# Pacing of the GpSimd indirect-DMA loops that build the seat map, look up the sources and gather the rows of x

A Trainium2 kernel in raw Bass, reviewed for correctness before it was run.

## The reference

~~~python
import numpy as np
import jax
import jax.numpy as jnp
def _softmax(x, axis=-1):
    return jax.nn.softmax(x, axis=axis)
def _gelu(x):
    return jax.nn.gelu(x, approximate=True)
def _silu(x):
    return jax.nn.silu(x)
def _sigmoid(x):
    return jax.nn.sigmoid(x)
def _layernorm(x, axis=-1, eps=1e-05):
    m = jnp.mean(x, axis=axis, keepdims=True)
    v = jnp.var(x, axis=axis, keepdims=True)
    return (x - m) / jnp.sqrt(v + eps)
def _scatter_add(tgt, idx, src, axis=0):
    return tgt.at[idx].add(src)
def _segment_sum(src, seg, n):
    return jax.ops.segment_sum(src, seg, n)
kernel_name = 'mk_gnn_preln_d4_gnn_r64_3d1b52'
def setup_inputs(seed: int=0):
    np.random.seed(seed)
    _w = jnp.asarray
    def _rec_inputs():
        import jax
        import jax.numpy as jnp
        _gk = jax.random.key(seed)
        x = -0.000202 + 1 * jax.random.normal(jax.random.fold_in(_gk, 1), (100000, 64), jnp.float32)
        src = jax.random.randint(jax.random.fold_in(_gk, 2), (50000,), 0, 100000, jnp.int32)
        dst = jax.random.randint(jax.random.fold_in(_gk, 3), (50000,), 0, 100000, jnp.int32)
        _o = jnp.argsort(dst, stable=True)
        src = src[_o]
        dst = dst[_o]
        edge_attr_64 = 7.68618e-05 + 1.00005 * jax.random.normal(jax.random.fold_in(_gk, 12), (50000, 64), jnp.float32)
        return (x, src, dst, edge_attr_64)
    x, src, dst, edge_attr_64 = _rec_inputs()
    def _L0_gnn_setup():
        import jax, jax.numpy as jnp
        import numpy as np
        N = 100000
        E = 25000
        C_IN = 64
        C_HID = 2 * C_IN
        C_OUT = 64
        def _sgconv(x, W, b, src, dst, n):
            loop = jnp.arange(n, dtype=src.dtype)
            s = jnp.concatenate([src, loop])
            d = jnp.concatenate([dst, loop])
            w = jnp.ones(s.shape[0], dtype=x.dtype)
            deg = jax.ops.segment_sum(w, d, num_segments=n)
            dinv = jnp.where(deg > 0, jax.lax.rsqrt(deg), 0.0)
            norm = dinv[s] * dinv[d]
            msgs = norm[:, None] * x[s]
            agg = jax.ops.segment_sum(msgs, d, num_segments=n)
            return agg @ W.T + b
        key = jax.random.key(seed)
        k1, k2, k3, k4, k5, k6, k7 = jax.random.split(key, 7)
        x = jax.random.normal(k1, (N, C_IN), dtype=jnp.float32)
        edge_index = jax.random.randint(k2, (2, E), 0, N, dtype=jnp.int64)
        lim3 = 1.0 / np.sqrt(C_IN)
        W3 = jax.random.uniform(k3, (C_HID, C_IN), jnp.float32, -lim3, lim3)
        b3 = jax.random.uniform(k4, (C_HID,), jnp.float32, -lim3, lim3)
        lim4 = 1.0 / np.sqrt(C_HID)
        W4 = jax.random.uniform(k5, (C_OUT, C_HID), jnp.float32, -lim4, lim4)
        b4 = jax.random.uniform(k6, (C_OUT,), jnp.float32, -lim4, lim4)
        return {'x': x, 'edge_index': edge_index, 'W3': W3, 'b3': b3, 'W4': W4, 'b4': b4}
    _L0_gnn_all = _L0_gnn_setup()
    _L0_gnn_in = {k: v for k, v in _L0_gnn_all.items() if k in ('W3', 'b3', 'W4', 'b4')}
    del _L0_gnn_all
    def _L1_gnn_setup():
        import jax, jax.numpy as jnp
        import numpy as np
        N_NODES = 100000
        N_EDGES = 15625
        D_IN = 64
        D_OUT = 64
        key = jax.random.key(seed)
        k_x, k_ei, k_ea, k_w, k_b = jax.random.split(key, 5)
        x = jax.random.normal(k_x, (N_NODES, D_IN), dtype=jnp.float32)
        edge_index = jax.random.randint(k_ei, (2, N_EDGES), 0, N_NODES, dtype=jnp.int64)
        edge_attr = jax.random.normal(k_ea, (N_EDGES, D_IN), dtype=jnp.float32)
        bound = 1.0 / np.sqrt(D_IN)
        W = jax.random.uniform(k_w, (D_OUT, D_IN), dtype=jnp.float32, minval=-bound, maxval=bound)
        b = jax.random.uniform(k_b, (D_OUT,), dtype=jnp.float32, minval=-bound, maxval=bound)
        eps = jnp.zeros((), dtype=jnp.float32)
        return {'x': x, 'edge_index': edge_index, 'edge_attr': edge_attr, 'W': W, 'b': b, 'eps': eps}
    _L1_gnn_all = _L1_gnn_setup()
    _L1_gnn_in = {k: v for k, v in _L1_gnn_all.items() if k in ('W', 'b', 'eps')}
    del _L1_gnn_all
    def _L2_gnn_setup():
        import jax, jax.numpy as jnp
        import numpy as np
        N, E, D, K = (50000, 12500, 64, 8)
        ALPHA = 0.1
        def _edge_softmax(e, dst, n):
            m = jax.ops.segment_max(e, dst, num_segments=n)
            a = jnp.exp(e - m[dst])
            s = jax.ops.segment_sum(a, dst, num_segments=n)
            return a / s[dst]
        key = jax.random.key(seed)
        ks = jax.random.split(key, 4)
        x = jax.random.normal(ks[0], (N, D), dtype=jnp.float32)
        src = jax.random.randint(ks[1], (E,), 0, N, dtype=jnp.int32)
        dst = jax.random.randint(ks[2], (E,), 0, N, dtype=jnp.int32)
        attn_w = jax.random.normal(ks[3], (1, 2 * D), dtype=jnp.float32) * np.float32(1.0 / np.sqrt(2 * D))
        temp = np.asarray(ALPHA * (1.0 - ALPHA) ** np.arange(K + 1), dtype=np.float32)
        temp[-1] = np.float32((1.0 - ALPHA) ** K)
        return {'x': x, 'attn_w': attn_w, 'temp': jnp.asarray(temp), 'src': src, 'dst': dst}
    _L2_gnn_all = _L2_gnn_setup()
    _L2_gnn_in = {k: v for k, v in _L2_gnn_all.items() if k in ('attn_w', 'temp')}
    del _L2_gnn_all
    def _L3_gnn_setup():
        import jax, jax.numpy as jnp
        import numpy as np
        import math
        K = 10
        BETA = 2.0
        N_NODES = 100000
        N_EDGES = 15625
        HIDDEN = 64
        key = jax.random.key(seed)
        k1, k2, k3 = jax.random.split(key, 3)
        feat = jax.random.normal(k1, (N_NODES, HIDDEN), dtype=jnp.float32)
        src = jax.random.randint(k2, (N_EDGES,), 0, N_NODES, dtype=jnp.int64)
        dst = jax.random.randint(k3, (N_EDGES,), 0, N_NODES, dtype=jnp.int64)
        return {'feat': feat, 'src': src, 'dst': dst}
    _L3_gnn_all = _L3_gnn_setup()
    _L3_gnn_in = {k: v for k, v in _L3_gnn_all.items() if k in ()}
    del _L3_gnn_all
    return {'x': x, 'src': src, 'dst': dst, 'edge_attr_64': edge_attr_64, 'L0_gnn_W3': _L0_gnn_in['W3'], 'L0_gnn_b3': _L0_gnn_in['b3'], 'L0_gnn_W4': _L0_gnn_in['W4'], 'L0_gnn_b4': _L0_gnn_in['b4'], 'L1_gnn_W': _L1_gnn_in['W'], 'L1_gnn_b': _L1_gnn_in['b'], 'L1_gnn_eps': _L1_gnn_in['eps'], 'L2_gnn_attn_w': _L2_gnn_in['attn_w'], 'L2_gnn_temp': _L2_gnn_in['temp']}
def reference(x, src, dst, edge_attr_64, L0_gnn_W3, L0_gnn_b3, L0_gnn_W4, L0_gnn_b4, L1_gnn_W, L1_gnn_b, L1_gnn_eps, L2_gnn_attn_w, L2_gnn_temp):
    import jax
    import jax.numpy as jnp
    def _L0_gnn_ref(x, edge_index, W3, b3, W4, b4):
        import jax, jax.numpy as jnp
        import numpy as np
        N = 100000
        E = 25000
        C_IN = 64
        C_HID = 2 * C_IN
        C_OUT = 64
        def _sgconv(x, W, b, src, dst, n):
            loop = jnp.arange(n, dtype=src.dtype)
            s = jnp.concatenate([src, loop])
            d = jnp.concatenate([dst, loop])
            w = jnp.ones(s.shape[0], dtype=x.dtype)
            deg = jax.ops.segment_sum(w, d, num_segments=n)
            dinv = jnp.where(deg > 0, jax.lax.rsqrt(deg), 0.0)
            norm = dinv[s] * dinv[d]
            msgs = norm[:, None] * x[s]
            agg = jax.ops.segment_sum(msgs, d, num_segments=n)
            return agg @ W.T + b
        src, dst = (edge_index[0], edge_index[1])
        n = x.shape[0]
        h = jax.nn.relu(_sgconv(x, W3, b3, src, dst, n))
        return _sgconv(h, W4, b4, src, dst, n)
    def _L1_gnn_ref(x, edge_index, edge_attr, W, b, eps):
        import jax, jax.numpy as jnp
        import numpy as np
        N_NODES = 100000
        N_EDGES = 15625
        D_IN = 64
        D_OUT = 64
        src = edge_index[0]
        dst = edge_index[1]
        msg = jax.nn.relu(x[src] + edge_attr)
        agg = jax.ops.segment_sum(msg, dst, num_segments=x.shape[0])
        h = (1.0 + eps) * x + agg
        out = h @ W.T + b
        return jax.nn.relu(out)
    def _L2_gnn_ref(x, attn_w, temp, src, dst):
        import jax, jax.numpy as jnp
        import numpy as np
        N, E, D, K = (50000, 12500, 64, 8)
        ALPHA = 0.1
        def _edge_softmax(e, dst, n):
            m = jax.ops.segment_max(e, dst, num_segments=n)
            a = jnp.exp(e - m[dst])
            s = jax.ops.segment_sum(a, dst, num_segments=n)
            return a / s[dst]
        n, d = x.shape
        w_src = attn_w[0, :d]
        w_dst = attn_w[0, d:]
        h = x
        th = x * temp[0]
        for k in range(K):
            s1 = h @ w_src
            s2 = h @ w_dst
            e = jax.nn.leaky_relu(s1[src] + s2[dst])
            a = _edge_softmax(e, dst, n)
            h = jax.ops.segment_sum(h[src] * a[:, None], dst, num_segments=n)
            th = th + h * temp[k + 1]
        return th
    def _L3_gnn_ref(feat, src, dst):
        import jax, jax.numpy as jnp
        import numpy as np
        import math
        K = 10
        BETA = 2.0
        N_NODES = 100000
        N_EDGES = 15625
        HIDDEN = 64
        n = feat.shape[0]
        ones_e = jnp.ones(src.shape, dtype=feat.dtype)
        out_deg = jax.ops.segment_sum(ones_e, src, num_segments=n)
        in_deg = jax.ops.segment_sum(ones_e, dst, num_segments=n)
        src_norm = jnp.maximum(out_deg, 1.0) ** (-0.5)
        dst_norm = jnp.maximum(in_deg, 1.0) ** (-0.5)
        logs = [math.log(BETA + i) for i in range(1, K + 2)]
        denom = sum(logs)
        w = [l / denom for l in logs]
        h = feat
        out = w[0] * feat
        for step in range(K):
            m = (h * src_norm[:, None])[src]
            h = jax.ops.segment_sum(m, dst, num_segments=n)
            h = h * dst_norm[:, None]
            out = out + w[step + 1] * h
        return out
    edge_index = jnp.stack([src, dst])
    h = jnp.maximum(_layernorm(x, axis=-1), 0.0)
    x = x + _L0_gnn_ref(h, edge_index, L0_gnn_W3, L0_gnn_b3, L0_gnn_W4, L0_gnn_b4)
    h = jnp.maximum(_layernorm(x, axis=-1), 0.0)
    x = x + _L1_gnn_ref(h, edge_index, edge_attr_64, L1_gnn_W, L1_gnn_b, L1_gnn_eps)
    h = jnp.maximum(_layernorm(x, axis=-1), 0.0)
    x = x + _L2_gnn_ref(h, L2_gnn_attn_w, L2_gnn_temp, src, dst)
    h = jnp.maximum(_layernorm(x, axis=-1), 0.0)
    x = x + _L3_gnn_ref(h, src, dst)
    return x
_drawn_inputs = setup_inputs
def setup_inputs(seed=0):
    import zlib
    import numpy as np
    out = dict(_drawn_inputs(seed))
    spreads = {}
    factors = {}
    for name, (base, spread) in spreads.items():
        noise = np.random.default_rng([zlib.crc32(name.encode()), seed]).standard_normal(out[name].shape)
        drawn = base * np.exp(spread * noise) if base else spread * noise
        out[name] = jnp.asarray(drawn.astype(out[name].dtype))
    for name, factor in factors.items():
        out[name] = (out[name] * factor).astype(out[name].dtype)
    return out
~~~

## The kernel before

This version passed the check below.

Parts that the change does not touch are left out, as marked.

~~~python
_N, _E, _D = 100000, 50000, 64
def _build(nc, x, src, dst, edge_attr, W3, b3, W4, b4, W1, b1, eps, attn_w, temp, out):
    import math
    from contextlib import ExitStack
    import concourse.bass as bass
    from concourse import mybir
    f32, f16, i32 = mybir.dt.float32, mybir.dt.float16, mybir.dt.int32
    ALU = mybir.AluOpType
    ACT = mybir.ActivationFunctionType
    AXX = mybir.AxisListType.X
    ds = bass.ds
    P = 128
    N, E, D = _N, _E, _D
    HID = W3.shape[0]
    CH = 14
    NCH = 28
    COLS = CH * NCH
    EP = P * COLS
    assert EP >= E and NCH % 2 == 0
    LASTP = E - (P - 1) * COLS
    assert 0 < LASTP <= COLS
    FC = COLS
    XC = COLS + 2
    AW = D + 3
    REG = EP + 1
    ZERO = EP
    TILE = P * CH
    NT = -(-N // TILE)
    assert NT % 2 == 0
    LOB = 800
    NHI = -(-N // LOB)
    PAD = 1 << 20
    BIG = 1 << 22
    NEG = -1e38
    LN_EPS = 1e-5
    LEAK = 0.01
# ... lines 37 to 41 left out
    with ctx:
        def sb(name, shape, dt=f32):
            return ctx.enter_context(nc.sbuf_tensor(name, shape, dt))
        def sem(name):
            return ctx.enter_context(nc.semaphore(name))
        def dram(name, shape, dt=f32):
            return nc.dram_tensor(name, shape, dt, kind="Internal").ap()
        KINDS = "abcde"
        NK = len(KINDS)
# ... lines 51 to 64 left out
        X = sb("X", [P, XC, D])
# ... lines 66 to 99 left out
        F_DST, F_SEAT, F_SEAT_W, F_TAB_W, F_OUT, F_TSEAT = range(6)
        WI = sb("WI", [1, 16], i32)
        WB = sb("WB", [P, 16])
# ... lines 103 to 128 left out
        G = sb("G", [P, 2, CH, AW])
# ... lines 130 to 133 left out
        SL = 2 * CH * D
        shared = sb("shared", [P, 2 * SL + 4 * P])
        assert CH * P == SL
        U = shared[0:HID, 0:SL].rearrange("p (h q n) -> p h q n", h=2, q=CH // 2)
        ea = shared[:, SL:2 * SL].rearrange("p (s j f) -> p s j f", s=2, j=CH)
        DT = shared[:, 2 * SL:2 * SL + 2 * P].rearrange("p (a b) -> p a b", a=2)
        ET = shared[:, 2 * SL + 2 * P:2 * SL + 4 * P].rearrange("p (a b) -> p a b", a=2)
# ... lines 141 to 157 left out
        FR = sb("FR", [P, 2, AW])
# ... lines 159 to 163 left out
        WP = sb("WP", [1, 16], i32)
# ... lines 165 to 167 left out
        TF = sb("TF", [P, P + 1])
        IT = sb("IT", [P, P])
        MF = sb("MF", [P, P + 1])
# ... lines 171 to 192 left out
        NHOT = 7
# ... lines 194 to 206 left out
        TR = ctx.enter_context(nc.psum_tensor("TR", [P, 1024], f32))
        HP = ctx.enter_context(nc.psum_tensor("HP", [P, 4, 512], f32))
        TR1 = ctx.enter_context(nc.psum_tensor("TR1", [P, 1024], f32))
        MI = HP[:, 3, :]
        HALF = LOB // 2
        HI = HP[:, 0:2, 0:HALF]
# ... lines 213 to 221 left out
        ends_ready = sem("ends_ready")
        seated = [sem("seated0"), sem("seated1")]
        map_loaded = sem("map_loaded")
        hot_ready = sem("hot_ready")
        hot_used = sem("hot_used")
        counts_made = sem("counts_made")
        look_stored = sem("look_stored")
        found_some = [sem("found_some0"), sem("found_some1")]
        found_all = sem("found_all")
        flags_ready = sem("flags_ready")
# ... lines 232 to 245 left out
        order_ready = sem("order_ready")
        x_gathered = [sem("x_gathered0"), sem("x_gathered1")]
        x_front = sem("x_front")
        gathered = [sem("gathered0"), sem("gathered1")]
# ... lines 250 to 314 left out
        FIRST = 1
# ... lines 316 to 331 left out
        TILES = [t * TILE for t in range(NT - 1)] + [N - TILE]
        TR_OF = [TR, TR1]
        HALF_CH = CH // 2
        PIECES = [[(0, CH)], [(0, HALF_CH), (HALF_CH, CH)]]
        PARTS = [(0, 5), (5, 10), (10, CH)]
        SPLIT = NCH - K3
        EARLY = CH * SPLIT
        DEAD = CH * K3
        assert SPLIT % 2 == 0 and K3 % 2 == 0 and len(dead_rows) == K3
        HEAD, MID, EDGES = 5, 8, 1
        TAIL = [8]
# ... lines 343 to 346 left out
        WIDE = HALF_CH
        wide_rows = [wide_block[:, n * WIDE * NK * D:(n + 1) * WIDE * NK * D].rearrange("p (j f) -> p j f", j=WIDE)
                     for n in (0, 1)]
        def staged_rows(k, c):
            at = KINDS.index(k) * D
            return staged[:, ds(c * CH, CH), at:at + D]
        LEVELS = 4
        DURING = [10, 4, 2, 1, 0, 2]
        PAIRS = NT // 2 - 1
        block = ctx.enter_context(nc.Block())
        @block.sync
        def _(sp):
            r_used = [Reached(sp, f"sp_used{s}", FIRST) for s in (0, 1)]
            r_xf = [Reached(sp, f"sp_xf{s}", FIRST) for s in (0, 1)]
            sp.dma_start(w3[:, 0, :], W3).then_inc(loaded, 16)
            sp.dma_start(w3[:, 1, :], W3).then_inc(loaded, 16)
            sp.dma_start(w4[:, :], W4).then_inc(loaded, 16)
            sp.dma_start(w1[:, 0, :], W1).then_inc(loaded, 16)
            sp.dma_start(w1[:, 1, :], W1).then_inc(loaded, 16)
            sp.dma_start(b3c[:, :], b3.unsqueeze(1)).then_inc(loaded, 16)
            for t, v in ((b4b, b4), (b1b, b1), (tempb, temp)):
                sp.dma_start(t[:, :], v.unsqueeze(0).to_broadcast([P, t.shape[1]])).then_inc(loaded, 16)
            sp.dma_start(eps1[:, :], eps.unsqueeze(0).to_broadcast([P, 1])).then_inc(loaded, 16)
            sp.dma_start(attn[:, :], attn_w.to_broadcast([P, 2 * D])).then_inc(loaded, 16)
            for h in (0, 1):
                for k in (0, 1):
                    sp.dma_start(attnT[h * D:(h + 1) * D, k:k + 1],
                                 attn_w[:, k * D:(k + 1) * D].rearrange("o f -> f o")).then_inc(loaded, 16)
            sp.wait_ge(cleared, 1)
            B = P - 1
            for t, v, sh in ((dst0, dst, 0), (next0, dst, 1), (src0, src, 0)):
                sp.dma_start(t[0:B, :], v[sh:sh + B * COLS].rearrange("(p j) -> p j", j=COLS))\
                    .then_inc(loaded, 16)
                sp.dma_start(t[B:P, 0:LASTP - sh], v[B * COLS + sh:E].unsqueeze(0)).then_inc(loaded, 16)
            sp.dma_start(prev0[0:1, 1:COLS], dst[0:COLS - 1].unsqueeze(0)).then_inc(loaded, 16)
            sp.dma_start(prev0[1:B, :], dst[COLS - 1:B * COLS - 1].rearrange("(p j) -> p j", j=COLS))\
                .then_inc(loaded, 16)
            sp.dma_start(prev0[B:P, 0:LASTP + 1], dst[B * COLS - 1:E].unsqueeze(0)).then_inc(loaded, 16)
            sp.wait_ge(map_cleared, 1)
            sp.dma_start(seatmap.rearrange("(p j) f -> p (j f)", p=NHI), smap[0:NHI, :]).then_inc(map_init, 16)
            sp.wait_ge(zeros_ready, 1)
            for t, z in ((even_d, ZERO), (alt_d, ZERO), (even_e, ZERO), (alt_e, ZERO)):
                sp.dma_start(t[z:z + 1, :], zrow[:, 0:t.shape[1]]).then_inc(zeros_stored, 16)
            def load_tiles(first, last):
                with sp.Fori(first, last) as i:
                    for s in (0, 1):
                        sp.wait_ge(x_free[s], r_xf[s].reg)
                        sp.sem_inc(sp_waited, 1)
                        r_xf[s].skip(1)
                        sp.dma_start(xin[:, s, :, :], nodes(x, (2 * i + s) * TILE)).then_inc(x_loaded[s], 16)
            load_tiles(0, NT // 2 - 1)
            for s in (0, 1):
                sp.wait_ge(x_free[s], r_xf[s].reg)
                sp.sem_inc(sp_waited, 1)
                r_xf[s].skip(1)
                sp.dma_start(xin[:, s, :, :], nodes(x, TILES[NT - 2 + s])).then_inc(x_loaded[s], 16)
            sp.wait_ge(widths_ready, 1)
            for n in range(5):
                sp.dma_start(widths[n], wc[:, n:n + 1]).then_inc(widths_stored, 16)
            sp.wait_ge(widths_stored, 80)
            sp.dma_start(IT[0:5, 0:P], widths.rearrange("c p o -> c (p o)")).then_inc(widths_loaded, 16)
            r_eg = [Reached(sp, f"sp_edges{s}") for s in (0, 1)]
            def store_edges(c, s):
                sp.wait_ge(edges_gathered[s], r_eg[s].more(16 * CH))
                sp.sem_inc(sp_waited, 1)
                sp.dma_start(seats(attr, 0, c), edge_slot[s]).then_inc(edges_stored[s], 16)
            sp.wait_ge(widest_ready, 1)
            sp.dma_start(widest, fr[0:5, 6:7]).then_inc(widest_stored, 16)
            sp.wait_ge(widest_stored, 16)
            sp.dma_start(WB[:, 2:7], widest.rearrange("a o -> o a").to_broadcast([P, 5])).then_inc(widest_loaded, 16)
            with sp.Fori(0, EDGES) as i:
                store_edges(2 * i + MID, 0)
                store_edges(2 * i + (MID + 1), 1)
            for s in (0, 1):
                sp.wait_ge(x_free[s], r_xf[s].reg)
                sp.sem_inc(sp_waited, 1)
                sp.wait_ge(out_stored[s], FIRST + 16 * NT // 2)
                sp.sem_inc(sp_waited, 1)
            r_fs = Reached(sp, "sp_fs")
            r_st = {k: Reached(sp, f"sp_stored_{k}", FIRST) for k in "bc"}
            r_raw = [Reached(sp, f"sp_raw{s}", FIRST) for s in (0, 1)]
            def load_staged(k, c, s):
                sp.wait_ge(raw_stored[s], r_raw[s].reg)
                sp.sem_inc(sp_waited, 1)
                r_raw[s].skip(16)
                sp.dma_start(G[:, s, :, 0:D], staged_rows(k, c)).then_inc(staged_loaded[s], 16)
            for n, k in enumerate("abc"):
                if k == "c":
                    sp.wait_ge(attr_stored[0], 16 * MID)
                    sp.wait_ge(attr_stored[1], 16 * MID)
                    sp.wait_ge(edges_stored[0], 16 * EDGES)
                    sp.wait_ge(edges_stored[1], 16 * EDGES)
                    sp.wait_ge(tail_stored[0], 16 * (sum(TAIL) // 2))
                    sp.wait_ge(tail_stored[1], 16 * (sum(TAIL) // 2))
                if k == "a":
                    sp.wait_ge(seats_stored["a"][0], FIRST + 16 * NCH // 2)
                    sp.wait_ge(seats_stored["a"][1], FIRST + 16 * NCH // 2)
                else:
                    sp.wait_ge(stored[k], r_st[k].more(16 * NCH))
                sp.sem_inc(sp_waited, 1)
                sp.wait_ge(f_stored, r_fs.more(16))
                sp.sem_inc(sp_waited, 1)
                def load_own(c, s, late=False):
                    sp.wait_ge(used[s], r_used[s].reg)
                    sp.sem_inc(sp_waited, 1)
                    r_used[s].skip(1)
                    sp.dma_start(own[:, s, :, :], seat_rows(k, c)).then_inc(own_loaded[s], 16)
                    if k == "c" and not late:
                        sp.dma_start(ea[:, s, :, :], seats(attr, 0, c)).then_inc(ea_loaded[s], 16)
                with sp.Fori(0, SPLIT // 2) as i:
                    for s in (0, 1):
                        load_own(2 * i + s, s)
                        r_raw[s].skip(16)
                if k == "a":
                    for m in range(K3):
                        for h in (0, 1):
                            sp.wait_ge(staged_some[h], 16 * WIDE * (m + 1))
                            at = m * CH + h * WIDE
                            sp.dma_start(staged[:, at:at + WIDE, :], wide_rows[h]).then_inc(staged_stored[h], 16)
                        load_own(SPLIT + m, m % 2)
                        for h in (0, 1):
                            sp.wait_ge(staged_stored[h], FIRST + 16 * (m + 1))
                        sp.wait_ge(staged_ready, m + 1)
                        load_staged(k, m, m % 2)
                else:
                    sp.wait_ge(staged_ready, K3 + n)
                    with sp.Fori(0, K3 // 2) as i:
                        for s in (0, 1):
                            load_own(2 * i + (SPLIT + s), s, True)
                            load_staged(k, 2 * i + s, s)
            for s in (0, 1):
                r_used[s].skip(SPLIT // 2)
                r_raw[s].skip(16 * (SPLIT // 2))
            sp.wait_ge(staged_ready, K3 + 3)
            with sp.Fori(0, K3 // 2) as i:
                for s in (0, 1):
                    sp.wait_ge(used[s], r_used[s].reg)
                    sp.sem_inc(sp_waited, 1)
                    r_used[s].skip(1)
                    load_staged("d", 2 * i + s, s)
                    sp.dma_start(own[:, s, :, :], staged_rows("d", 2 * i + s)).then_inc(staged_loaded[s], 16)
            sp.wait_ge(step_done, K2 + 1)
            for n in range(K3):
                sp.dma_start(dead_rows[n], staged_rows("e", n)).then_inc(dead_gathered, 16)
            for n in range(K3):
                sp.wait_ge(dead_ready, n + 1)
                sp.dma_start(seats(alt_e, 0, SPLIT + (n - 1) % K3), dead_rows[(n - 1) % K3]).then_inc(dead_stored, 16)
        @block.gpsimd
        def _(pool):
            r_step = Reached(pool, "pool_steps")
            r_used = [Reached(pool, f"pool_used{s}", FIRST) for s in (0, 1)]
            r_raw = [Reached(pool, f"pool_raw{s}", FIRST) for s in (0, 1)]
            r_lk = [Reached(pool, f"pool_lk{s}") for s in (0, 1)]
            r_fg = Reached(pool, "pool_fg")
            r_fr = Reached(pool, "pool_fr")
            r_fs = Reached(pool, "pool_fs")
            r_sd = Reached(pool, "pool_sd")
            zero = pool.alloc_register("pool_zero")
            bound = pool.alloc_register("pool_bound")
            pool.reg_mov(zero, 0)
            def last_row(table):
                pool.reg_add(bound, zero, table.shape[0] - 1)
            def gather(to, table, index, s):
                pool.indirect_dma_start(to, None, table, bass.IndirectOffsetOnAxis(ap=index, axis=0),
                                        bounds_check=bound, oob_is_err=False).then_inc(s, 16)
            def scatter(table, index, frm, s):
                pool.indirect_dma_start(table, bass.IndirectOffsetOnAxis(ap=index, axis=0), frm, None,
                                        bounds_check=bound, oob_is_err=False).then_inc(s, 16)
            pool.iota(placeI[:, :], pattern=[[1, COLS]], base=0, channel_multiplier=COLS).then_inc(pool_step, 1)
            pool.wait_ge(pool_step, r_step.more(1))
            pool.sem_inc(pool_waited, 1)
            pool.iota(p512[:, :], pattern=[[1, 1]], base=0, channel_multiplier=512).then_inc(pool_step, 1)
            pool.wait_ge(pool_step, r_step.more(1))
            pool.sem_inc(pool_waited, 1)
            pool.iota(iotaN, pattern=[[1, LOB]], base=0, channel_multiplier=LOB).then_inc(pool_step, 1)
            pool.wait_ge(pool_step, r_step.more(1))
            pool.sem_inc(pool_waited, 1)
            pool.iota(iota16[:, :], pattern=[[1, LOB]], base=0, channel_multiplier=0,
                      allow_small_or_imprecise_dtypes=True).then_inc(pool_step, 1)
            pool.wait_ge(pool_step, r_step.more(1))
            pool.sem_inc(pool_waited, 1)
            pool.memset(ident[:, :], 0.0).then_inc(pool_step, 1)
            pool.wait_ge(pool_step, r_step.more(1))
            pool.sem_inc(pool_waited, 1)
            pool.affine_select(out=ident[:, :], in_=ident[:, :], compare_op=ALU.not_equal, fill=1.0,
                               base=0, pattern=[[-1, P]], channel_multiplier=1).then_inc(pool_step, 1)
            pool.wait_ge(pool_step, r_step.more(1))
            pool.sem_inc(pool_waited, 1)
            pool.sem_inc(iotas, 1)
            pool.wait_ge(ends_ready, 1)
            pool.wait_ge(map_init, 16)
            last_row(seatmap)
            for c in range(NCH):
                if c >= 2:
                    pool.wait_ge(seated[c % 2], 16 * CH * (c // 2))
                for j in range(c * CH, c * CH + CH):
                    scatter(seatmap, end0[:, j:j + 1], place0[:, j:j + 1], seated[c % 2])
            for s in (0, 1):
                pool.wait_ge(seated[s], 16 * CH * (NCH // 2))
            pool.dma_start(smap[0:NHI, :], seatmap.rearrange("(p j) f -> p (j f)", p=NHI)).then_inc(map_loaded, 16)
            pool.wait_ge(counts_made, 1)
            pool.wait_ge(map_loaded, 16)
            pool.tensor_copy(lookN[0:NHI, :, 0], smap[0:NHI, :]).then_inc(pool_step, 1)
            pool.wait_ge(pool_step, r_step.more(1))
            pool.sem_inc(pool_waited, 1)
            pool.dma_start(lookup.rearrange("(p j) f -> p j f", p=NHI), lookN[0:NHI, :, :])\
                .then_inc(look_stored, 16)
            pool.wait_ge(look_stored, 16)
            last_row(lookup)
            for c in range(NCH):
                if c >= 2:
                    pool.wait_ge(found_some[c % 2], 16 * CH * (c // 2))
                for j in range(c * CH, c * CH + CH):
                    gather(found[:, j, :], lookup, src0[:, j:j + 1], found_some[c % 2])
            for s in (0, 1):
                pool.wait_ge(found_some[s], 16 * CH * (NCH // 2))
            pool.sem_inc(found_all, 1)
            r_fl = Reached(pool, "pool_fl")
            r_sh = Reached(pool, "pool_sh")
            r_fls = Reached(pool, "pool_fls")
            r_cs = Reached(pool, "pool_cs")
            r_cr = Reached(pool, "pool_cr")
            at_turn = pool.alloc_register("pool_turn")
            def look_at(c, s):
                pool.tensor_copy(idxs[:, s, :], cols(listI, c)).then_inc(pool_step, 1)
                pool.wait_ge(pool_step, r_step.more(1))
                pool.sem_inc(pool_waited, 1)
                last_row(flagtab)
                for j in range(CH):
                    gather(look[:, s, j:j + 1], flagtab, idxs[:, s, j:j + 1], looked[s])
            def take(c, s):
                pool.wait_ge(looked[s], r_lk[s].more(16 * CH))
                pool.sem_inc(pool_waited, 1)
                pool.tensor_copy(cols(got, c), look[:, s, :]).then_inc(pool_step, 1)
                pool.wait_ge(pool_step, r_step.more(1))
                pool.sem_inc(pool_waited, 1)
            with pool.Fori(0, LEVELS + 1):
                pool.wait_ge(flags_ready, r_fl.more(1))
                pool.sem_inc(pool_waited, 1)
                pool.dma_start(flagtab.rearrange("(p j) f -> p (j f)", p=P), flags[:, :]).then_inc(flags_stored, 16)
                pool.wait_ge(counts_ready, r_cr.more(1))
                pool.sem_inc(pool_waited, 1)
                pool.dma_start(counts, cn[:, 0:1]).then_inc(counts_stored, 16)
                pool.wait_ge(counts_stored, r_cs.more(16))
                pool.sem_inc(pool_waited, 1)
                pool.dma_start(row[:, 1, 0:P], counts.rearrange("p o -> o p")).then_inc(counts_loaded, 16)
                pool.wait_ge(flags_stored, r_fls.more(16))
                pool.sem_inc(pool_waited, 1)
                pool.wait_ge(short_ready, r_sh.more(1))
                pool.sem_inc(pool_waited, 1)
                last_row(flagtab)
                short_cols = pool.value_load(shortI[0:1, 0:1], min_val=0, max_val=COLS)
                for s in (0, 1):
                    look_at(s, s)
                pool.reg_mov(at_turn, 0)
                with pool.Fori(1, NCH // 2) as i:
                    with pool.If(i * (2 * CH) < short_cols):
                        for s in (0, 1):
                            take(2 * i + (s - 2), s)
                            look_at(2 * i + s, s)
                        pool.reg_add(at_turn, at_turn, 1)
                last_turn = pool.snap(at_turn, min_val=0, max_val=NCH // 2 - 1)
                for s in (0, 1):
                    take(last_turn * 2 + s, s)
                pool.sem_inc(look_done, 1)
            half = CH // 2
            def attr_rows(c):
                last_row(edge_attr)
                for h in (0, 1):
                    if c:
                        pool.wait_ge(attr_stored[h], 16 * c)
                    for j in range(h * half, h * half + half):
                        gather(G[:, 1, j, 0:D], edge_attr, eidx[:, c * CH + j:c * CH + j + 1], attr_gathered[h])
                for h in (0, 1):
                    at = c * CH + h * half
                    pool.wait_ge(attr_gathered[h], 16 * half * (c + 1))
                    pool.dma_start(attr.rearrange("(p j) f -> p j f", p=P)[:, at:at + half, :],
                                   G[:, 1, h * half:h * half + half, 0:D]).then_inc(attr_stored[h], 16)
            pool.wait_ge(seats_ordered, 1)
            for c in range(HEAD):
                attr_rows(c)
            pool.wait_ge(order_ready, 1)
            last_row(x)
            for c in range(NCH):
                if c >= 2:
                    pool.wait_ge(x_gathered[c % 2], 16 * CH * (c // 2))
                for j in range(c * CH, c * CH + CH):
                    gather(X[:, j, :], x, dst_gat[:, j:j + 1], x_gathered[c % 2])
            gather(X[:, FC, :], x, fidx[:, F_DST:F_DST + 1], x_front)
            for c in range(HEAD, MID):
                attr_rows(c)
            for k in KINDS:
                for s in (0, 1):
                    pool.wait_ge(dense_stored[k][s], FIRST + 16 * NT // 2)
            for s in (0, 1):
                pool.wait_ge(out_stored[s], FIRST + 16 * NT // 2)
            pool.wait_ge(seats_cleared, 64)
            def edge_rows(c, s):
                last_row(edge_attr)
                for j in range(CH):
                    gather(edge_slot[s][:, j, :], edge_attr, eidx[:, c * CH + j:c * CH + j + 1], edges_gathered[s])
            edge_rows(MID, 0)
            for h in (0, 1):
                pool.wait_ge(attr_stored[h], 16 * MID)
            edge_rows(MID + 1, 1)
            for s in (0, 1):
                pool.wait_ge(edges_stored[s], 16 * EDGES)
            r_ref = Reached(pool, "pool_refilled")
            def refill(k, c):
                pool.tensor_copy(idxs[:, 0, :], idxA[:, ds(c * CH + EARLY, CH)]).then_inc(pool_step, 1)
                pool.wait_ge(pool_step, r_step.more(1))
                pool.sem_inc(pool_waited, 1)
                last_row(tab)
                for j in range(CH):
                    gather(spare[:, j, :], tab, idxs[:, 0, j:j + 1], refilled)
                pool.wait_ge(refilled, r_ref.more(16 * CH))
                pool.sem_inc(pool_waited, 1)
                pool.dma_start(staged_rows(k, c), spare[:, :, :]).then_inc(refilled, 16)
                pool.wait_ge(refilled, r_ref.more(16))
                pool.sem_inc(pool_waited, 1)
            def refill_all(k):
                many = pool.value_load(againI[0:1, 1:2], min_val=0, max_val=1)
                with pool.If(many > 0):
                    with pool.Fori(0, K3) as c:
                        refill(k, c)
                pool.sem_inc(staged_ready, 1)
            r_wide = [Reached(pool, f"pool_wide{h}", FIRST) for h in (0, 1)]
            def stage_rows():
                many = pool.value_load(againI[0:1, 1:2], min_val=0, max_val=1)
                for m in range(K3):
                    last_row(whole)
                    for h in (0, 1):
                        pool.wait_ge(staged_stored[h], r_wide[h].reg)
                        pool.sem_inc(pool_waited, 1)
                        r_wide[h].skip(16)
                        for j in range(WIDE):
                            at = m * CH + h * WIDE + j
                            gather(wide_rows[h][:, j, :], whole, idxD[:, at:at + 1], staged_some[h])
                    with pool.If(many > 0):
                        for h in (0, 1):
                            pool.wait_ge(staged_stored[h], r_wide[h].reg)
                            pool.sem_inc(pool_waited, 1)
                        refill("a", m)
                    pool.sem_inc(staged_ready, 1)
            tails = [0, 0]
            def tail_rows(first, n):
                last_row(edge_attr)
                for c in range(first, first + n):
                    s = c % 2
                    if tails[s]:
                        pool.wait_ge(tail_stored[s], 16 * tails[s])
                    for j in range(CH):
                        gather(ea[:, s, j, :], edge_attr, eidx[:, c * CH + j:c * CH + j + 1], tail_gathered)
                    pool.wait_ge(tail_gathered, 16 * CH * (sum(tails) + 1))
                    tails[s] += 1
                    pool.dma_start(seats(attr, 0, c), ea[:, s, :, :]).then_inc(tail_stored[s], 16)
            def sweep(k):
                if k != "a":
                    refill_all(k)
                last_row(tab)
                for c in range(SPLIT):
                    s = c % 2
                    pool.wait_ge(used[s], r_used[s].reg)
                    pool.sem_inc(pool_waited, 1)
                    r_used[s].skip(1)
                    pool.wait_ge(raw_stored[s], r_raw[s].reg)
                    pool.sem_inc(pool_waited, 1)
                    r_raw[s].skip(16)
                    for j in range(CH):
                        to = gathered_rest if k == "d" and s == 1 and j >= HALF_CH else gathered[s]
                        gather(G[:, s, j, 0:D], tab, idxA[:, c * CH + j:c * CH + j + 1], to)
                if k == "c":
                    last_row(edge_attr)
                    for c in range(SPLIT, NCH):
                        s = c % 2
                        pool.wait_ge(used[s], r_used[s].reg)
                        pool.sem_inc(pool_waited, 1)
                        r_used[s].skip(1)
                        for j in range(CH):
                            gather(ea[:, s, j, :], edge_attr, eidx[:, c * CH + j:c * CH + j + 1], edges_late[s])
                for s in (0, 1):
                    if k != "c":
                        r_used[s].skip(K3 // 2)
                    r_raw[s].skip(16 * (K3 // 2))
            def narrow_sweep(table, k, W, done, rest, widths=WI):
                wide_to = pool.value_load(widths[0:1, ds(k, 1)], min_val=0, max_val=COLS)
                with pool.Fori(0, NCH // 2) as i:
                    with pool.If(i * (2 * CH) < wide_to):
                        for s in (0, 1):
                            pool.wait_ge(used[s], r_used[s].reg)
                            pool.sem_inc(pool_waited, 1)
                            r_used[s].skip(1)
                            pool.wait_ge(raw_stored[s], r_raw[s].reg)
                            pool.sem_inc(pool_waited, 1)
                            r_raw[s].skip(16)
                            pool.tensor_copy(idxs[:, s, :], cols(idxC, 2 * i + s)).then_inc(pool_step, 1)
                            pool.wait_ge(pool_step, r_step.more(1))
                            pool.sem_inc(pool_waited, 1)
                            if s == 0:
                                pool.wait_ge(f_stored, r_fs.reg)
                                pool.sem_inc(pool_waited, 1)
                            last_row(table)
                            for j in range(CH):
                                gather(G[:, s, j, 0:W], table, idxs[:, s, j:j + 1], rest if s == 1 and j >= HALF_CH else done[s])
            def front_sums(table, at, last, W):
                for s in (0, 1):
                    pool.wait_ge(raw_stored[s], r_raw[s].reg)
                    pool.sem_inc(pool_waited, 1)
                last_row(table)
                gather(tcar[:, 0:W], table, fidx[:, last:last + 1], f_gathered)
                gather(FR[:, 0, 0:W], table, fidx[:, at:at + 1], f_gathered)
            def front_rows(table, col, frm, wait=True):
                pool.wait_ge(f_ready, r_fr.more(1))
                pool.sem_inc(pool_waited, 1)
                last_row(table)
                scatter(table, fidx[:, col:col + 1], frm, f_stored)
                r_fs.skip(16)
                if wait:
                    pool.wait_ge(f_stored, r_fs.reg)
                    pool.sem_inc(pool_waited, 1)
            r_stored = {k: Reached(pool, f"pool_stored_{k}", FIRST) for k in "bcd"}
            for s in (0, 1):
                pool.wait_ge(seats_stored["a"][s], FIRST + 16 * NCH // 2)
            pool.sem_inc(pool_waited, 1)
            front_rows(tab, F_TAB_W, fown[:, 0, :])
            sweep("a")
            stage_rows()
            front_sums(raw, F_SEAT, F_TSEAT, D)
            front_rows(tab, F_TAB_W, rowsB[:, 0, :])
            pool.wait_ge(stored["b"], r_stored["b"].more(16 * NCH))
            pool.sem_inc(pool_waited, 1)
            sweep("b")
            tail_rows(TAIL0, TAIL[0])
            front_sums(raw, F_SEAT, F_TSEAT, D)
            front_rows(tab, F_TAB_W, rowsC[:, 0, :])
            pool.wait_ge(stored["c"], r_stored["c"].more(16 * NCH))
            pool.sem_inc(pool_waited, 1)
            sweep("c")
            front_sums(raw, F_SEAT, F_TSEAT, D)
            front_rows(tab, F_TAB_W, rowsD[:, 0, 0:D])
            pool.wait_ge(stored["d"], r_stored["d"].more(16 * NCH))
            pool.sem_inc(pool_waited, 1)
            pool.wait_ge(zeros_stored, 64)
            pool.wait_ge(step_done, r_sd.more(1))
            pool.sem_inc(pool_waited, 1)
            def attention_end(to):
                front_sums(to, F_SEAT, F_TSEAT, AW)
                front_rows(to, F_SEAT_W, FR[:, 0, :], False)
                pool.wait_ge(step_done, r_sd.more(1))
                pool.sem_inc(pool_waited, 1)
            sweep("d")
            attention_end(alt_d)
            with pool.Fori(1, K2 // 2) as n:
                for table, to, k in ((alt_d, even_d, 2 * n), (even_d, alt_d, 2 * n + 1)):
                    narrow_sweep(table, k, AW, gathered, gathered_rest)
                    attention_end(to)
            narrow_sweep(alt_d, K2, AW, gathered, gathered_rest)
            attention_end(even_d)
            for s in (0, 1):
                pool.wait_ge(seats_stored["e"][s], FIRST + 16 * NCH // 2)
            pool.sem_inc(pool_waited, 1)
            front_rows(tab, F_TAB_W, rowsE[:, 0, :])
            r_er = Reached(pool, "pool_er")
            r_es = Reached(pool, "pool_es", 16 * CH * K3)
            def early_rows(a, b):
                if a == 0:
                    pool.wait_ge(early_ready, r_er.more(1))
                    pool.sem_inc(pool_waited, 1)
                last_row(out)
                for j in range(a, b):
                    scatter(out, oidx[:, j:j + 1], rowsA[:, j, :], early_stored)
            def last_step(table, to, k):
                narrow_sweep(table, k, D, gathered3, gathered3_rest, WP)
                early_rows(0, CH - 4)
                pool.wait_ge(dead_stored, 16 * K3)
                pool.sem_inc(pool_waited, 1)
# ... lines 823 to 1226 left out
        def _(dve):
# ... lines 1228 to 1803 left out
            def rows_of_a(c, s, first=False):
                dve.wait_ge(x_gathered[s], r_x[s].more(16 * CH))
                v.tensor_copy(chn[:, 0, :], dinv[:, ds(c * CH, CH)])
                spread_of(xcols(c), CH)
# ... lines 1808 to 2424 left out
_ARGS = ["x", "src", "dst", "edge_attr_64", "L0_gnn_W3", "L0_gnn_b3", "L0_gnn_W4", "L0_gnn_b4",
         "L1_gnn_W", "L1_gnn_b", "L1_gnn_eps", "L2_gnn_attn_w", "L2_gnn_temp"]
def kernel(**inputs):
# ... lines 2428 to 2433 left out
    for name in _ARGS:
# ... lines 2435 to 2438 left out
        args.append(nc.dram_tensor(f"in_{name}", a.shape, mybir.dt.from_np(a.dtype), kind="ExternalInput").ap())
    out = nc.dram_tensor("out", [_N, _D], mybir.dt.float32, kind="ExternalOutput").ap()
# ... lines 2441 to 2444 left out
~~~

## The change

Three unrolled loops on the GpSimd queue issue 392 indirect DMAs each and paused every 14 of them until an earlier group of the same parity had landed. The change drops these pauses, so the queue generates descriptors back to back and the DMA engines stay fed. Completion is still tracked on the two parity semaphores of each loop, by the closing waits for the first two loops and by the consumer's chunk waits for the gather of x.

~~~diff
--- before.py
+++ after.py
@@ -536,10 +536,8 @@
             pool.wait_ge(ends_ready, 1)
             pool.wait_ge(map_init, 16)
             last_row(seatmap)
             for c in range(NCH):
-                if c >= 2:
-                    pool.wait_ge(seated[c % 2], 16 * CH * (c // 2))
                 for j in range(c * CH, c * CH + CH):
                     scatter(seatmap, end0[:, j:j + 1], place0[:, j:j + 1], seated[c % 2])
             for s in (0, 1):
                 pool.wait_ge(seated[s], 16 * CH * (NCH // 2))
@@ -553,10 +551,8 @@
                 .then_inc(look_stored, 16)
             pool.wait_ge(look_stored, 16)
             last_row(lookup)
             for c in range(NCH):
-                if c >= 2:
-                    pool.wait_ge(found_some[c % 2], 16 * CH * (c // 2))
                 for j in range(c * CH, c * CH + CH):
                     gather(found[:, j, :], lookup, src0[:, j:j + 1], found_some[c % 2])
             for s in (0, 1):
                 pool.wait_ge(found_some[s], 16 * CH * (NCH // 2))
@@ -627,10 +623,8 @@
                 attr_rows(c)
             pool.wait_ge(order_ready, 1)
             last_row(x)
             for c in range(NCH):
-                if c >= 2:
-                    pool.wait_ge(x_gathered[c % 2], 16 * CH * (c // 2))
                 for j in range(c * CH, c * CH + CH):
                     gather(X[:, j, :], x, dst_gat[:, j:j + 1], x_gathered[c % 2])
             gather(X[:, FC, :], x, fidx[:, F_DST:F_DST + 1], x_front)
             for c in range(HEAD, MID):
~~~

## The check

The check is the build for the chip, then a run in the instruction-level simulator with its race detector on. The run must end, and the outputs must be finite and agree with the reference within bounds. The ways it can end:

A. it passes
B. a data race: two accesses to the same memory (SBUF, PSUM or DRAM) that nothing orders, a PSUM bank conflict among them
C. a semaphore race: a wait that different increments can meet, or an increment or clear that is not ordered with a wait and can change what the wait sees
D. deadlock or hang: instructions wait on each other for ever, whether the build finds the cycle, the simulator stops, or the run times out
E. NaN or inf turns up in an output or on the way
F. wrong values: finite, but they differ from the reference by more than the check allows
G. a read of memory that was never written or still holds another tile's data, or an access out of bounds
H. the build refuses the kernel: no space, an operand or instruction that the hardware rules do not allow, or a check of the builder such as low-precision accumulation
I. the chip stops the program with an error

## The review, before the run

The change removes only waits. The question for each loop is who else relied on the order that its wait gave.

**Counts.** `CH = 14` and `NCH = 28`, so each parity semaphore receives 14 chunks × 14 DMAs × 16 = 3136. The closing waits ask for `16 * CH * (NCH // 2)` = 3136. No total changes, so no wait becomes unreachable and a deadlock is unlikely.

**Seat map (`seated`).** The scatters write `seatmap` from `end0` and `place0`. The only consumer visible is the load back into `smap`, which follows `pool.wait_ge(seated[s], 16 * CH * (NCH // 2))` for both parities. A full total can be met in only one way, by every increment. The old code already kept up to 28 scatters into this table unordered, so their rows must not clash in a way that matters. This looks safe.

**Source lookup (`found_some`).** Each gather writes its own column `found[:, j, :]`. The table is stored and waited on first, through `look_stored`. Consumers are released by `pool.sem_inc(found_all, 1)`, after both full totals. This looks safe.

**Gather of x (`x_gathered`).** This loop has no closing wait on GpSimd. The consumer is the vector engine, chunk by chunk: `dve.wait_ge(x_gathered[s], r_x[s].more(16 * CH))` in `rows_of_a`, followed by work on `xcols(c)`. It waits for partial totals 224, 448, 672 and so on for each parity.

In the old code, chunk 2 could not be issued until `x_gathered[0]` had reached 16·14·1 = 224. At that moment only chunk 0 had ever incremented it, so 224 meant that columns 0–13 of `X` had landed. Chunk 4 waited for 448 in the same way, and so on to chunk 27. The removed line was therefore more than a throttle: it gave each partial value one meaning.

In the new code even-parity gathers of different chunks can be in flight together on `x_gathered[0]`. Chunk 0 can deliver 13 × 16 = 208 plus 15 of its last gather's 16, with a gather of chunk 2 supplying the missing one. The count is then 224 while some partitions of one column of chunk 0 are still unwritten. Every partial value has this fault; only the last, 3136, is unambiguous.

Issuing from one queue does not repair it. The Trainium skill, "DMA: Bandwidth & Descriptors", says that the SDMA engines finish independently, that DMAs from one queue are not ordered in completion, and that two DMAs in flight on one semaphore can satisfy a wait before the first has landed. The kernel follows this elsewhere: half chunks get a separate `gathered_rest`, and `stage_rows` waits on `staged_stored[h]` before it reuses `staged_some[h]`.

The vector read of `X` against the gather's write is then also unordered. The ambiguous wait is the root, and a detector that checks which increments can meet a wait should report it first. In a run that happened to complete in order, the values would still be right.

**Other checks.**
- `fidx` column `F_DST` is gathered into `X[:, FC, :]` on its own semaphore `x_front`, which is unaffected.
- Bounds registers: `last_row(...)` still precedes each loop and is not rewritten inside it.
- `attr_rows` uses `G[:, 1, ...]` and its own semaphores, with its waits unchanged.
- Shapes, dtypes, allocations and numerics are untouched.
- Ring capacity: more indirect DMAs can now be outstanding than the 28 before. This is a small risk of a stall or an error.

**Least trusted place:** the pairing of the unpaced `x_gathered` loop with the partial waits in `rows_of_a`. A pass would need the detector to treat completions of one GpSimd queue as ordered.

Chances: A 13%, B 8%, C 72%, D 3%, E 0.5%, F 1%, G 1%, H 0.5%, I 1%.

Forecast: C

## The result

The version failed with a semaphore race.

~~~text
SemaphoreRace: DVE (I-12821) waits for semaphore $137 x_gathered0 >= 224, which can be met by Pool (I-1838) (incremented it to 16), Pool (I-1839) (incremented it to 32), Pool (I-1840) (incremented it to 48), Pool (I-1841) (incremented it to 64), Pool (I-1842) (incremented it to 80), Pool (I-1843) (incremented it to 96), Pool (I-1844) (incremented it to 112), Pool (I-1845) (incremented it to 128), Pool (I-1846) (incremented it to 144), Pool (I-1847) (incremented it to 160), Pool (I-1848) (incremented it to 176), Pool (I-1849) (incremented it to 192), Pool (I-1850) (incremented it to 208), Pool (I-1851) (incremented it to 224) and also by Pool (I-1838) (incremented it to 16), Pool (I-1839) (incremented it to 32), Pool (I-1840) (incremented it to 48), Pool (I-1841) (incremented it to 64), Pool (I-1842) (incremented it to 80), Pool (I-1843) (incremented it to 96), Pool (I-1844) (incremented it to 112), Pool (I-1845) (incremented it to 128), Pool (I-1846) (incremented it to 144), Pool (I-1847) (incremented it to 160), Pool (I-1848) (incremented it to 176), Pool (I-1849) (incremented it to 192), Pool (I-1850) (incremented it to 208), Pool (I-1851) (incremented it to 224), Pool (I-1866) (incremented it to 240), Pool (I-1867) (incremented it to 256), Pool (I-1868) (incremented it to 272) [cut]
~~~

## The repair

A later version passed the same check. Against the failing version:

~~~diff
--- before.py
+++ after.py
@@ -556,31 +556,23 @@
                     gather(found[:, j, :], lookup, src0[:, j:j + 1], found_some[c % 2])
             for s in (0, 1):
                 pool.wait_ge(found_some[s], 16 * CH * (NCH // 2))
             pool.sem_inc(found_all, 1)
             r_fl = Reached(pool, "pool_fl")
             r_sh = Reached(pool, "pool_sh")
             r_fls = Reached(pool, "pool_fls")
             r_cs = Reached(pool, "pool_cs")
             r_cr = Reached(pool, "pool_cr")
-            at_turn = pool.alloc_register("pool_turn")
             def look_at(c, s):
-                pool.tensor_copy(idxs[:, s, :], cols(listI, c)).then_inc(pool_step, 1)
-                pool.wait_ge(pool_step, r_step.more(1))
-                pool.sem_inc(pool_waited, 1)
-                last_row(flagtab)
-                for j in range(CH):
-                    gather(look[:, s, j:j + 1], flagtab, idxs[:, s, j:j + 1], looked[s])
-            def take(c, s):
+                for j in range(c * CH, c * CH + CH):
+                    gather(got[:, j:j + 1], flagtab, listI[:, j:j + 1], looked[s])
+            def look_landed(s):
                 pool.wait_ge(looked[s], r_lk[s].more(16 * CH))
-                pool.sem_inc(pool_waited, 1)
-                pool.tensor_copy(cols(got, c), look[:, s, :]).then_inc(pool_step, 1)
-                pool.wait_ge(pool_step, r_step.more(1))
                 pool.sem_inc(pool_waited, 1)
             with pool.Fori(0, LEVELS + 1):
                 pool.wait_ge(flags_ready, r_fl.more(1))
                 pool.sem_inc(pool_waited, 1)
                 pool.dma_start(flagtab.rearrange("(p j) f -> p (j f)", p=P), flags[:, :]).then_inc(flags_stored, 16)
                 pool.wait_ge(counts_ready, r_cr.more(1))
                 pool.sem_inc(pool_waited, 1)
                 pool.dma_start(counts, cn[:, 0:1]).then_inc(counts_stored, 16)
                 pool.wait_ge(counts_stored, r_cs.more(16))
@@ -588,28 +580,25 @@
                 pool.dma_start(row[:, 1, 0:P], counts.rearrange("p o -> o p")).then_inc(counts_loaded, 16)
                 pool.wait_ge(flags_stored, r_fls.more(16))
                 pool.sem_inc(pool_waited, 1)
                 pool.wait_ge(short_ready, r_sh.more(1))
                 pool.sem_inc(pool_waited, 1)
                 last_row(flagtab)
                 short_cols = pool.value_load(shortI[0:1, 0:1], min_val=0, max_val=COLS)
                 for s in (0, 1):
                     look_at(s, s)
-                pool.reg_mov(at_turn, 0)
-                with pool.Fori(1, NCH // 2) as i:
-                    with pool.If(i * (2 * CH) < short_cols):
+                for i in range(1, NCH // 2):
+                    with pool.If(short_cols > i * (2 * CH)):
                         for s in (0, 1):
-                            take(2 * i + (s - 2), s)
+                            look_landed(s)
                             look_at(2 * i + s, s)
-                        pool.reg_add(at_turn, at_turn, 1)
-                last_turn = pool.snap(at_turn, min_val=0, max_val=NCH // 2 - 1)
                 for s in (0, 1):
-                    take(last_turn * 2 + s, s)
+                    look_landed(s)
                 pool.sem_inc(look_done, 1)
             half = CH // 2
             def attr_rows(c):
                 last_row(edge_attr)
                 for h in (0, 1):
                     if c:
                         pool.wait_ge(attr_stored[h], 16 * c)
                     for j in range(h * half, h * half + half):
                         gather(G[:, 1, j, 0:D], edge_attr, eidx[:, c * CH + j:c * CH + j + 1], attr_gathered[h])
@@ -618,18 +607,20 @@
                     pool.wait_ge(attr_gathered[h], 16 * half * (c + 1))
                     pool.dma_start(attr.rearrange("(p j) f -> p j f", p=P)[:, at:at + half, :],
                                    G[:, 1, h * half:h * half + half, 0:D]).then_inc(attr_stored[h], 16)
             pool.wait_ge(seats_ordered, 1)
             for c in range(HEAD):
                 attr_rows(c)
             pool.wait_ge(order_ready, 1)
             last_row(x)
             for c in range(NCH):
+                if c >= 2:
+                    pool.wait_ge(x_gathered[c % 2], 16 * CH * (c // 2))
                 for j in range(c * CH, c * CH + CH):
                     gather(X[:, j, :], x, dst_gat[:, j:j + 1], x_gathered[c % 2])
             gather(X[:, FC, :], x, fidx[:, F_DST:F_DST + 1], x_front)
             for c in range(HEAD, MID):
                 attr_rows(c)
             for k in KINDS:
                 for s in (0, 1):
                     pool.wait_ge(dense_stored[k][s], FIRST + 16 * NT // 2)
             for s in (0, 1):
@@ -718,36 +709,34 @@
                         r_used[s].skip(1)
                         for j in range(CH):
                             gather(ea[:, s, j, :], edge_attr, eidx[:, c * CH + j:c * CH + j + 1], edges_late[s])
                 for s in (0, 1):
                     if k != "c":
                         r_used[s].skip(K3 // 2)
                     r_raw[s].skip(16 * (K3 // 2))
             def narrow_sweep(table, k, W, done, rest, widths=WI):
                 wide_to = pool.value_load(widths[0:1, ds(k, 1)], min_val=0, max_val=COLS)
-                with pool.Fori(0, NCH // 2) as i:
-                    with pool.If(i * (2 * CH) < wide_to):
+                last_row(table)
+                for i in range(NCH // 2):
+                    with pool.If(wide_to > i * (2 * CH)):
                         for s in (0, 1):
                             pool.wait_ge(used[s], r_used[s].reg)
                             pool.sem_inc(pool_waited, 1)
                             r_used[s].skip(1)
                             pool.wait_ge(raw_stored[s], r_raw[s].reg)
                             pool.sem_inc(pool_waited, 1)
                             r_raw[s].skip(16)
-                            pool.tensor_copy(idxs[:, s, :], cols(idxC, 2 * i + s)).then_inc(pool_step, 1)
-                            pool.wait_ge(pool_step, r_step.more(1))
-                            pool.sem_inc(pool_waited, 1)
-                            if s == 0:
+                            if i == 0 and s == 0:
                                 pool.wait_ge(f_stored, r_fs.reg)
                                 pool.sem_inc(pool_waited, 1)
-                            last_row(table)
                             for j in range(CH):
-                                gather(G[:, s, j, 0:W], table, idxs[:, s, j:j + 1], rest if s == 1 and j >= HALF_CH else done[s])
+                                at = (2 * i + s) * CH + j
+                                gather(G[:, s, j, 0:W], table, idxC[:, at:at + 1], rest if s == 1 and j >= HALF_CH else done[s])
             def front_sums(table, at, last, W):
                 for s in (0, 1):
                     pool.wait_ge(raw_stored[s], r_raw[s].reg)
                     pool.sem_inc(pool_waited, 1)
                 last_row(table)
                 gather(tcar[:, 0:W], table, fidx[:, last:last + 1], f_gathered)
                 gather(FR[:, 0, 0:W], table, fidx[:, at:at + 1], f_gathered)
             def front_rows(table, col, frm, wait=True):
                 pool.wait_ge(f_ready, r_fr.more(1))
~~~

## Which parts matter

Each of these was run through the same check:

- only the part of the repair at lines 627 to 627 (from `for j in range(c * CH, c * CH + CH):`) of the failing version: passed the check
- only the part of the repair at lines 727 to 728 (from `with pool.Fori(0, NCH // 2) as i:`) of the failing version: failed with a semaphore race, as before
- only the part of the repair at lines 736 to 744 (from `pool.tensor_copy(idxs[:, s, :], cols(idxC, 2 * i + s)).then_inc(pool_s`) of the failing version: was refused by the build ("ValueError: Cannot take boolean of RuntimeValue at compile time! Try & or | instead /   line 2432, in kernel: _build(nc, *args, out) /   line 494, in _build: @block.gpsimd")

## Why

**The fault.** The change removed this pair from the loop that gathers x:

`if c >= 2:`
`pool.wait_ge(x_gathered[c % 2], 16 * CH * (c // 2))`

This loop has no closing wait on GpSimd. Its consumer is the vector engine in `rows_of_a`, which takes the chunks one at a time with `dve.wait_ge(x_gathered[s], r_x[s].more(16 * CH))`. Each step asks for 16 × 14 = 224 more on one of two semaphores, while 14 chunks share each semaphore.

**How the message arises.** The first set in the message is I-1838 to I-1851. That is 14 instructions, the gathers of chunk 0, and they take `x_gathered0` from 16 to 224. The numbers I-1852 to I-1865 are missing: 14 instructions, which fits chunk 1 on `x_gathered1`. I-1866 raises the same semaphore to 240, so it is the first gather of chunk 2.

With the wait gone, nothing holds chunk 2 back until chunk 0 has landed. Two different sets of increments can therefore stand behind `>= 224`, and the checker reports that. The message is cut before the second set ends.

The concrete danger is a mixed count. Thirteen gathers of chunk 0 give 208, 15 of the last gather's 16 parts give 223, and one part of a chunk 2 gather gives 224. The vector engine then goes on with one share of chunk 0 missing. The message does not print that interleaving; it follows from the arithmetic and from DMA completions being unordered.

**The repair.** The decisive part is the wait put back at line 627. That part alone passed the check. With it, chunk 2 is issued only after `x_gathered[0]` has reached 224, and at that time only chunk 0 has incremented it. Any later increment then comes after all of chunk 0, so a vector wait that first sees 240 is still right. Chunk 4 waits for 448 in the same way, and so on to chunk 27. This cures the ordering rather than hiding a report.

**What has nothing to do with it.**
- The removed waits on `seated` and `found_some` stay removed in the passing run of the part at line 627. Both loops end in `16 * CH * (NCH // 2)` = 3136 for each parity, which is the whole total and needs every increment. Nothing in them had to be restored.
- The `narrow_sweep` part at lines 727 to 728 alone failed with the semaphore race as before.
- The part at lines 736 to 744 alone was refused by the build. It brings `if i == 0 and s == 0:` while `i` still comes from `pool.Fori`, and a runtime value cannot be tested in Python. That run says nothing about the race.
- The rewritten `look_at`, `look_landed` and `short_cols` loop was not run alone. Since the line 627 part passes without it, it is not needed.

**What is not settled.** Only the first report is shown. By the same arithmetic each of the 13 partial thresholds per parity is ambiguous, and only the last, 3136, is not; no run shows reports for the others. It is also not shown whether the detector would have gone on to report a data race on `X`. Giving each chunk in flight its own semaphore should also remove the ambiguity; not run.

## On a chip

Yes, it could do harm: the vector engine could read columns of `X` in which some partitions have not been written yet. This rests on the Trainium skill, "DMA: Bandwidth & Descriptors", which reports stale partitions seen on trn2 when two DMAs in flight shared one semaphore. This kernel was not run on a chip.

## The review in hindsight

The forecast was right in letter, place and mechanism. The deciding step was to ask of each loop who waits on its semaphore, and for which value. That separated the first two loops, which end in a wait for the whole 3136, from the x gather, whose consumer waits for partial totals.

The sentence that carried it was "it gave each partial value one meaning": the removed wait was read as part of the consumer's protocol and not merely as a throttle on the queue. The message's first set of 14 increments, and its second set, which repeats those 14 and goes on at I-1866, match that count.

The review also called the `seated` and `found_some` loops safe. The run of the line 627 part agrees as far as this check goes, since it passed with those waits still gone. No real flaw shows.

## What to carry to other kernels

Before removing a wait that looks like pacing, find every wait on the same semaphore, on any engine, and see whether it asks for a partial or the full total. A full total needs every increment, so its meaning does not change; whether the wait also guarded the reuse of a buffer or limited the DMAs outstanding has to be checked separately. A partial total over DMAs does not name a fixed set of transfers if DMAs of a later group can start before it is reached, because DMAs in flight on one semaphore may complete in any order. Keep such a pacing wait, or give each group in flight its own semaphore.
